# A change to a kernel

A Trainium2 kernel in raw Bass. Each change is traced through the code before it is run; then its result is given, and at the end why.

## The inputs

From the reference program:

~~~python
kernel_name = 'mk_flamingo_gated_d1_seqx_r8_3669c9'
~~~

The reference program's inputs, by name, type and shape:

~~~text
x: float32 [32, 128, 128]
ctx_1024: float32 [32, 120, 128]
mask_SxS2_ik0: int32 [128, 120]
g_xattn: float32 [1]
g_ffn: float32 [1]
L0_xattn_Wq: float32 [128, 128]
L0_xattn_bq: float32 [128]
L0_xattn_Wk: float32 [128, 128]
L0_xattn_bk: float32 [128]
L0_xattn_Wv: float32 [128, 128]
L0_xattn_bv: float32 [128]
L0_xattn_Wo: float32 [128, 128]
L0_xattn_bo: float32 [128]
L0_ffn_gate_w: float32 [128, 8]
L0_ffn_gate_b: float32 [8]
L0_ffn_w1: float32 [8, 128, 512]
L0_ffn_b1: float32 [8, 512]
L0_ffn_w2: float32 [8, 512, 128]
L0_ffn_b2: float32 [8, 128]
~~~

## The kernel

This version passes the check below. Parts that the changes do not touch are left out, as marked.

~~~python
from contextlib import ExitStack
import concourse.bass as bass
from concourse import mybir
F32 = mybir.dt.float32
F32R = mybir.dt.float32r
I32 = mybir.dt.int32
U32 = mybir.dt.uint32
ALU = mybir.AluOpType
ACT = mybir.ActivationFunctionType
AX_X = mybir.AxisListType.X
B, LQ, D = 32, 128, 128
LK = 120
NH, DK = 16, 8
NE, FF = 8, 512
NC = FF // 128
GB = 4
NG = B // GB
HG = 4
NHG = NH // HG
NP = GB * NHG
TOK = GB * LQ
KEYS = GB * LK
EPS = 1e-5
MASKED = -1e30
NR = GB * NG + 6
EXTRAS = {0: (("V", 0), ("C", 1)), 1: (("K", 1), ("PROJ", -1)),
          2: (("Z", 1), ("Q", 1)), 3: (("Z2", -1), ("GATE", -1))}
FIRST = ("C", "K", "Z", "Q", "V")
SB = (5, 1, 2)
NB = len(SB)
SB0 = [sum(SB[:b]) for b in range(NB)]
LAST = [SB0[b] + SB[b] for b in range(NB)]
TS = 256
TH = TS // 128
FULL = [(2 * n * TOK - NE * (TS - 1)) // TS for n in LAST[:-1]]
HS = 128
SINGLES = NE + 1
PAIRED = ((2 * NG * TOK + NE * (HS - 1)) // HS - SINGLES + 1) // 2
NTB = [n - b for n, b in zip(FULL + [PAIRED], [0] + FULL)] + [SINGLES]
UNIT = [TS] * NB + [HS]
NPH = len(NTB)
NTM = max(NTB)
CAP = NG * TOK
NJ = CAP // TS
ROWS = NE * CAP + NE * TS
W_B1 = FF + NC * D
W_B2 = W_B1 + NC
WROW = W_B2 + D
NW = 4
NZ = 6
ROUTE_1, ROUTE = 4, 17
R_COUNT = 10
R_POS = 13
NTAB = 13
ZW, Z_TOK, Z_EXP = D + 4, D, D + 1
NYO = 10
NDP = NYO + 4
TRASH = 2 + NDP * TS
UB = GB // 2
NU = B // UB
NYG = 6
NPT = 8
ZROW = 8 * ZW
NIT = 48
LEAD = TH + 1
OPENING = ((-2, (0, 1)), (-1, (2,)))
CA = NC // TH
PAIRS = 4
DRAIN_PAIRS = {32: 4, 33: 3, 34: 3, 35: 2, 36: 2, 37: 2}
NEVER = 10 ** 6
def tile_order():
    pairs = NTB[NB - 1]
    run = -(-pairs // ((SINGLES + 1) // 2))
    order, single = [(b, i) for b in range(NB - 1) for i in range(NTB[b])], 0
    for i in range(pairs):
        order.append((NB - 1, i))
        if i % run == run - 1:
            two = range(single, min(single + 2, SINGLES))
            order += [(NB, c) for c in two]
            single += len(two)
    return order + [(NB, c) for c in range(single, SINGLES)]
TILES = tile_order()
NT = len(TILES)
def halves(n):
    return UNIT[TILES[n][0]] // HS
HALF = [(n, r) for n in range(NT) for r in range(halves(n))]
NH2 = len(HALF)
HALF0 = [HALF.index((n, 0)) for n in range(NT)] + [NH2]
SUBS = 2 * (NH2 + TH)
def round_plan():
    subs, k, j = {}, B, 0
    while j < SUBS and k < NR:
        n = 2 * DRAIN_PAIRS.get(k, PAIRS)
        subs[k] = list(range(j, min(j + n, SUBS)))
        j, k = j + n, k + 1
    return subs
PLAN = round_plan()
OPEN = B - 1
ROUND_OF = {j: k for k, js in PLAN.items() for j in js}
PLANNED = len(ROUND_OF)
FIRST_SUB = min(PLAN, default=B)
LAST_U = min(NHG * (FIRST_SUB - 1) + 1, NHG * B - 1)
STEPS = [o[0] for o in OPENING] + list(range(SUBS // 2))
STEP = {i: m for m, i in enumerate(STEPS)}
def rows_in(i):
    if i < 0:
        return dict(OPENING)[i]
    return (i + LEAD,) if i + LEAD < NH2 else ()
def rows_out(i):
    return i - TH if i >= TH else None
def chunks(i):
    n, r = HALF[i]
    each = NC // halves(n)
    return range(r * each, (r + 1) * each)
ZT_THROUGH = [sum(1 for i in STEPS[:m + 1] if rows_in(i)) for m in range(len(STEPS))]
YO_THROUGH = [sum(1 for i in STEPS[:m + 1] if rows_out(i) is not None) for m in range(len(STEPS))]
H_THROUGH = [sum(len(chunks(i)) for i in range(a + 1)) for a in range(NH2)]
STEP_OF_ROWS = {q: m for m, i in enumerate(STEPS) for q in rows_in(i)}
def late_u(a):
    return a % 2 == 0
def in_u(n):
    return n % 2 == 1 and n <= LAST_U
def prior_t(n):
    return max([m for m in range(max(n - 3, 0), n) if in_u(m) == in_u(n)], default=-1)
def sb_of(F):
    return max(b for b in range(NB) if SB0[b] <= F)
def entries_of(k):
    G, p = divmod(k, GB)
    found = []
    for one in EXTRAS[p]:
        F = G + one[1] if one else -1
        if one and (0 < F if one[0] in FIRST else 0 <= F) and F < NG:
            found.append((one[0], F))
        else:
            found.append(None)
    if p == 1 and not found[0] and 0 <= G - 2 < NG:
        found[0] = ("RANK", G - 2)
    return found
def riding(F):
    return ("RANK", F) not in ENTRY
def entry_order():
    order = [(name, 0) for name in FIRST]
    for k in range(NR):
        order += [key for key in entries_of(k) if key]
    return {key: n for n, key in enumerate(order)}
ENTRY = entry_order()
def rank_with(k):
    G, p = divmod(k + 1, GB)
    return G - 2 if p == 1 and 0 <= G - 2 < NG and riding(G - 2) else None
def at(group, per_group, k):
    return group * per_group + k
def wait(eng, sem, value):
    if value > 0:
        eng.wait_ge(sem, value)
def build(nc, x, ctx, mask, g_x, g_f, wq, bq, wk, bk, wv, bv, wo, bo, gate_w, gate_b, w1, b1, w2, b2,
          ident, sel, iota, hmask, out):
    with ExitStack() as es:
        def sb(name, shape, dt=F32):
            return es.enter_context(nc.sbuf_tensor(name, shape, dt))
        def ps(name):
            return es.enter_context(nc.psum_tensor(name, [128, 512], F32))
        def sem(name):
            return es.enter_context(nc.semaphore(name))
        zs = nc.dram_tensor("zs", [ROWS, ZW], F32, kind="Internal").ap()
        res = nc.dram_tensor("res", [TRASH + 2 * B * LQ, D], F32, kind="Internal").ap()
        wpk = nc.dram_tensor("wpk", [NE, 128, WROW], F32, kind="Internal").ap()
        b2d = nc.dram_tensor("b2d", [NE, D], F32, kind="Internal").ap()
        X = sb("X", [128, B, D])
        ctx_sb = sb("ctx_sb", [LK, B, D])
        I = sb("I", [128, 128])
        I_r = sb("I_r", [128, 128], F32R)
        iota_sb = sb("iota_sb", [128, NE])
        it_i = sb("it_i", [128, NIT], I32)
        it = sb("it", [128, NIT])
        tok_i = sb("tok_i", [128, B], I32)
        tokf = sb("tokf", [128, B])
        tri_i = sb("tri_i", [128, 128], I32)
        tri = sb("tri", [128, 128], F32R)
        zero = sb("zero", [128, ZROW])
        one_f = sb("one_f", [128, 128])
        jt = sb("jt", [128, NJ])
        odd8 = sb("odd8", [128, NE])
        ones = sb("ones", [128, 128], F32R)
        ebase = sb("ebase", [128, NE])
        upto = sb("upto", [128, NE, NE])
        hm = sb("hm", [128, HG])
        mbias = sb("mbias", [128, LK])
        mb_r = sb("mb_r", [128, LK], F32R)
        mask_i = sb("mask_i", [128, LK], I32)
        mtmp = sb("mtmp", [128, 4])
        gx = sb("gx", [128, 1])
        gf = sb("gf", [128, 1])
        tx = sb("tx", [128, 1])
        tf = sb("tf", [128, 1])
        wq_sb = sb("wq_sb", [128, NHG, 32])
        wk_sb = sb("wk_sb", [128, NHG, 32])
        bq_raw = sb("bq_raw", [128, NHG])
        bk_raw = sb("bk_raw", [128, NHG])
        bqn = sb("bqn", [128, 1])
        bkn = sb("bkn", [128, 1])
        wv_sb = sb("wv_sb", [128, D])
        bv_sb = sb("bv_sb", [128, 1])
        bvb = sb("bvb", [128, 128])
        wo_sb = sb("wo_sb", [128, D])
        bo_sb = sb("bo_sb", [128, D])
        wg_sb = sb("wg_sb", [128, NE])
        bg_sb = sb("bg_sb", [128, NE])
        b2_sb = sb("b2_sb", [128, NE])
        b2t = sb("b2t", [NE, D])
        eps4 = sb("eps4", [128, GB])
        mhalf4 = sb("mhalf4", [128, GB])
        stat1 = sb("stat1", [128, GB, 6])
        mv1 = sb("mv1", [128, NG, GB, 2])
        rstd1 = sb("rstd1", [128, NG, 2, GB])
        stat2 = sb("stat2", [128, GB, 6])
        mv2 = sb("mv2", [128, GB, 2])
        rstd2 = sb("rstd2", [128, 2, GB])
        z1 = sb("z1", [128, GB, D])
        z2 = sb("z2", [128, 2, GB, ZW])
        z1T = sb("z1T", [128, TOK])
        cT = sb("cT", [128, KEYS])
        Q = sb("Q", [128, 2, TOK])
        Kb = sb("Kb", [128, 2, HG, KEYS])
        Kt = sb("Kt", [128, KEYS])
        Vm = sb("Vm", [LK, 2, GB * HG, NHG * (32 + DK)])
        oneV = sb("oneV", [LK, NHG, 32])
        nmax = sb("nmax", [128, 4, HG])
        P = sb("P", [128, 4, HG, LK])
        PT = sb("PT", [LK, NPT, HG * LQ])
        orec = sb("orec", [128, LQ])
        OT = sb("OT", [128, 2, TOK])
        xb = sb("xb", [128, GB, D])
        z2T = sb("z2T", [128, TOK])
        gs = sb("gs", [128, GB, NE])
        tot = sb("tot", [128, NE])
        top = sb("top", [128, GB, 8])
        idx = sb("idx", [128, GB, 8], U32)
        idxf = sb("idxf", [128, GB, 2])
        diff = sb("diff", [128, GB])
        ediff = sb("ediff", [128, GB])
        esum = sb("esum", [128, GB])
        prec = sb("prec", [128, GB])
        pw = sb("pw", [128, NG, 2, GB])
        hot = sb("hot", [128, NG, 2, GB, NE])
        Mh = sb("Mh", [128, GB, NE], F32R)
        CU = sb("CU", [128, B + 1, NE], F32R)
        pe8 = sb("pe8", [128, GB, NE])
        pm = sb("pm", [128, 2, GB, NE])
        posf = sb("posf", [128, NG, 2, GB])
        posu = sb("posu", [128, NG, 2, GB], U32)
        tcmp = sb("tcmp", [128, NE, NJ])
        nt8 = sb("nt8", [128, NE])
        all8 = sb("all8", [128, NE])
        g8 = sb("g8", [128, NE])
        st8 = sb("st8", [128, NE])
        left8 = sb("left8", [128, NE])
        used = sb("used", [128, NE + 1])
        first = sb("first", [128, NPH])
        tend = sb("tend", [128, NE, NE])
        end8 = sb("end8", [128, NE])
        icmp = sb("icmp", [128, NTM, NE])
        imul = sb("imul", [128, NTM, NE])
        exf = sb("exf", [128, NPH, NTM])
        stf = sb("stf", [128, NTM])
        rowa = sb("rowa", [128, NTM])
        rowt = sb("rowt", [128, NTM])
        tab = sb("tab", [128, NPH, 2, NTM], I32)
        wbuf = sb("wbuf", [128, NW, WROW])
        zin = sb("zin", [128, NZ, TH, ZW])
        zT = sb("zT", [128, 2, TS])
        H = sb("H", [128, 2, NC, TS])
        yo = sb("yo", [128, NYO, TH, D])
        dpos = sb("dpos", [128, NDP, TH], U32)
        dsum = sb("dsum", [128, NDP, TH])
        own_i = sb("own_i", [128, NDP * TH], I32)
        own = sb("own", [128, NDP, TH])
        yg = sb("yg", [128, NYG, UB, 2, D])
        spare = sb("spare", [128, 1])
        Sb = [ps(f"S{g}") for g in range(NHG)]
        Tb = ps("T")
        Eb = ps("E")
# ... lines 282 to 329 left out
        scat = [sem(f"scat{r}") for r in range(2)]
        w_in = [sem(f"w_in{r}") for r in range(NW)]
        z_in = [sem(f"z_in{r}") for r in range(NZ)]
        zt_done = sem("zt_done")
# ... lines 334 to 337 left out
        dsum_done = sem("dsum_done")
        y_out = [sem(f"y_out{r}") for r in range(NYO)]
        yg_in = [sem(f"yg_in{r}") for r in range(NYG)]
        comb_first = sem("comb_first")
# ... lines 342 to 344 left out
        N_FIRST = 16 * 5
        N_CONST = 16 * 9
        N_WPK = 16 * (NE + 3)
        X_PARTS = ((GB, 2 * GB), (2 * GB, B))
        C_PARTS = ((0, GB), (GB, 2 * GB), (2 * GB, B))
        def group_x(G):
            return X[:, G * GB:(G + 1) * GB, :]
        def batch_x(G, i):
            return X[:, G * GB + i, :]
        def bank(*key):
            return Sb[ENTRY[key]] if ENTRY[key] < NHG else Eb
        def ranked(eng, F):
            if riding(F):
                eng.wait_ge(rank_read, sum(1 for f in range(F + 1) if riding(f)))
            else:
                freed(eng, "RANK", F)
        def ready(eng, *key):
            eng.wait_ge(e_ready, ENTRY[key] + 1)
        def freed(eng, *key):
            eng.wait_ge(e_free, ENTRY[key] + 1)
        def copied(eng, n):
            if n >= 0 and n % NHG >= 2:
                eng.wait_ge(pt_act, 2 * (n // NHG) + n % NHG - 1)
            elif n >= 0:
                eng.wait_ge(pt_dve, 2 * (n // NHG) + n % NHG + 1)
        def t_bank(n):
            return Ub if in_u(n) else Tb
        def u_bank(a):
            return Tb if late_u(a) else Ub
        def y_bank(m):
            return Sb[m % 2]
        def sent(r, n):
            return 16 * sum(halves(m) for m in range(r, n, NYO))
        def stored(eng):
            for r in range(NYO):
                wait(eng, y_out[r], sent(r, NT))
        def table_ready(eng, ph):
            eng.wait_ge(table_step, NTAB * (ph + 1))
        def zt_part(q):
            return zT[:, q // 2 % 2, q % 2 * HS:q % 2 * HS + HS]
        def h_part(q):
            return slice(q % 2 * HS, q % 2 * HS + HS)
        def unit_x(u):
            return X[:, u * UB:(u + 1) * UB, :]
        @block.sync
        def _(sp):
# ... lines 391 to 421 left out
            def load_w(n):
                ph, i = TILES[n]
                wait(sp, yo_done, HALF0[max(n - NW + 1, 0)])
                if i == 0:
                    table_ready(sp, ph)
                e = sp.value_load(tab[0:1, ph, 1, i:i + 1], min_val=0, max_val=NE - 1)
                sp.dma_start(wbuf[:, n % NW, :], wpk[bass.ds(e, 1)].squeeze(0)).then_inc(w_in[n % NW], 16)
            def load_z(n):
                ph, i = TILES[n]
                if i == 0:
                    table_ready(sp, ph)
                    for q in range(2):
                        sp.wait_ge(scat[q], 16 * 2 * GB * ((LAST[min(ph, NB - 1)] + 1 - q) // 2))
                if n >= NZ:
                    sp.wait_ge(zt_done, ZT_THROUGH[STEP_OF_ROWS[HALF0[n - NZ + 1] - 1]])
                row = sp.value_load(tab[0:1, ph, 0, i:i + 1], min_val=0, max_val=ROWS - UNIT[ph])
                sp.dma_start(zin[:, n % NZ, 0:halves(n), :], zs[bass.ds(row, UNIT[ph])].rearrange("(h p) d -> p h d", p=128)
                             ).then_inc(z_in[n % NZ], 16)
            def load_results(u):
                if u >= NYG:
                    sp.wait_ge(comb_done, u - NYG + 1)
                sp.dma_start(yg[:, u % NYG, :, :, :].rearrange("p i k d -> p (i k) d"),
                             res[TRASH:].rearrange("(p c) d -> p c d", p=LQ)[:, 2 * UB * u:2 * UB * (u + 1), :]
                             ).then_inc(yg_in[u % NYG], 16)
            def result(u):
                sp.wait_ge(comb_done, u + 1)
                sp.dma_start(out[u * UB:(u + 1) * UB].rearrange("b q d -> q b d"), unit_x(u)).then_inc(out_done, 16)
            sp.wait_ge(wpk_done, N_WPK)
            w_next = z_next = 0
            for n in range(NT):
                ahead = FULL[-1] if ROUND_OF.get(2 * HALF0[n + 1] - 1, NEVER) <= GB * (NG + 1) + 1 else NT
                while z_next < min(n + NZ, ahead) or w_next < min(n + NW, ahead):
                    if z_next < min(n + NZ, ahead):
                        load_z(z_next)
                        z_next += 1
                    if w_next < min(n + NW, ahead):
                        load_w(w_next)
                        w_next += 1
# ... lines 460 to 468 left out
        def _(pe):
            mm = nc.tensor.matmul
            def entry(*key):
                if ENTRY[key] >= len(FIRST):
                    pe.wait_ge(e_free, ENTRY[key])
                return bank(*key)
            def z_entry(G):
                a = entry("Z", G)
                pe.wait_ge(z1_done, G + 1)
                for i in range(GB):
                    last = nc.tensor.transpose(a[:, i * LQ:(i + 1) * LQ], z1[:, i, :], I[:])
                last.then_inc(e_ready, 1)
            def c_entry(G):
                a = entry("C", G)
                pe.wait_ge(in_ctx[min(G, 2)], 16)
                for i in range(GB):
                    last = nc.tensor.transpose(a[:, i * LK:(i + 1) * LK], ctx_sb[:, G * GB + i, :], I[0:LK, 0:LK])
                last.then_inc(e_ready, 1)
            def k_entry(G):
                a = entry("K", G)
                freed(pe, "C", G)
                mm(a[:, 0:KEYS], wk_sb[:].rearrange("p g r -> p (g r)"), cT[:], start=True, stop=True).then_inc(e_ready, 1)
            def q_entry(G):
                a = entry("Q", G)
                freed(pe, "Z", G)
                mm(a[:], wq_sb[:].rearrange("p g r -> p (g r)"), z1T[:], start=True, stop=True).then_inc(e_ready, 1)
            def v_entry(G):
                a = entry("V", G)
                freed(pe, "C", G)
                for i in range(GB):
                    last = mm(a[0:LK, i * D:(i + 1) * D], cT[:, i * LK:(i + 1) * LK], wv_sb[:], start=True, stop=True)
                last.then_inc(e_ready, 1)
            def add_mask(n):
                if n < NHG:
                    freed(pe, FIRST[n], 0)
                else:
                    pe.wait_ge(s_free, n - NHG + 1)
                mm(Sb[n % NHG][:, 0:HG * LK].rearrange("p (j k) -> p j k", j=HG), I_r[:],
                   mb_r[:].unsqueeze(1).broadcast_to((128, HG, LK)), start=True, stop=False)
            def scores(k):
                G, i = divmod(k, GB)
                if i == 0:
                    freed(pe, "Q", G)
                    pe.wait_ge(kb_done, G + 1)
                    pe.wait_ge(kb_first, 1)
                for g in range(NHG):
                    r = slice(32 * g, 32 * g + 32)
                    mm(Sb[g][:, 0:HG * LK].rearrange("p (j k) -> p j k", j=HG), Q[r, G % 2, i * LQ:(i + 1) * LQ],
                       Kb[r, G % 2, :, i * LK:(i + 1) * LK], start=False, stop=True,
                       tile_position=(32 * g, 0)).then_inc(s_ready, 1)
            def transposes(n):
                pe.wait_ge(s_free, n + 1)
                copied(pe, prior_t(n))
                for j in range(HG):
                    last = nc.tensor.transpose(t_bank(n)[0:LK, j * LQ:(j + 1) * LQ], P[:, n % 4, j, :], I[:])
                last.then_inc(t_ready, 1)
            def values(k):
                G, i = divmod(k, GB)
                copied(pe, NHG * k + 1)
                copied(pe, NHG * k + NHG - 1)
                if i == 0:
                    freed(pe, "V", G)
                pe.wait_ge(o_free, k + 1)
                for g in range(NHG):
                    for j in range(HG):
                        mm(Ob[32 * j:32 * j + 32, 0:LQ], Vm[:, G % 2, i * HG + j, 32 * g:32 * g + 32],
                           PT[:, (NHG * k + g) % NPT, j * LQ:(j + 1) * LQ],
                           start=(g == 0), stop=(g == NHG - 1), tile_position=(0, 32 * j))
            def sums(k):
                for g in range(NHG):
                    for j in range(HG):
                        last = mm(Ob[32 * j:32 * j + 32, LQ:2 * LQ], oneV[:, g, :],
                                  PT[:, (NHG * k + g) % NPT, j * LQ:(j + 1) * LQ],
                                  start=(g == 0), stop=(g == NHG - 1), tile_position=(0, 32 * j))
                F = rank_with(k)
                if F is not None:
                    last = ranks(F, Ob[:, 2 * LQ:512])
                last.then_inc(pv_done, 1)
            def proj_entry(G):
                a = entry("PROJ", G)
                pe.wait_ge(o_free, at(G, GB, GB) + 1)
                for i in range(GB):
                    last = mm(a[:, i * D:(i + 1) * D], OT[:, G % 2, i * LQ:(i + 1) * LQ], wo_sb[:], start=True, stop=True)
                last.then_inc(e_ready, 1)
            def z2_entry(F):
                a = entry("Z2", F)
                pe.wait_ge(z2_done, F + 1)
                for i in range(GB):
                    last = nc.tensor.transpose(a[:, i * LQ:(i + 1) * LQ], z2[:, F % 2, i, 0:D], I[:])
                last.then_inc(e_ready, 1)
            def gate_entry(F):
                a = entry("GATE", F)
                freed(pe, "Z2", F)
                for i in range(GB):
                    last = mm(a[:, i * NE:(i + 1) * NE], z2T[:, i * LQ:(i + 1) * LQ], wg_sb[:], start=True, stop=True)
                last.then_inc(e_ready, 1)
            def ranks(F, a):
                c0 = F * GB
                pe.wait_ge(route_step, at(F, ROUTE, R_COUNT))
                mm(a[:, 0:GB * NE], tri[:], Mh[:].rearrange("p i e -> p (i e)"), start=True, stop=False)
                last = mm(a[:, 0:GB * NE], ones[:], CU[:, c0:c0 + GB, :].rearrange("p i e -> p (i e)"), start=False,
                          stop=True)
                if F + 1 in LAST:
                    last = mm(a[:, GB * NE:(GB + 1) * NE], ones[:], CU[:, c0 + GB, :], start=True, stop=True)
                return last
            def rank_entry(F):
                a = entry("RANK", F)
                ranks(F, a).then_inc(e_ready, 1)
            entries = {"Z": z_entry, "C": c_entry, "K": k_entry, "Q": q_entry, "V": v_entry, "PROJ": proj_entry,
                       "Z2": z2_entry, "GATE": gate_entry, "RANK": rank_entry}
            def first_product(a):
                n, r = HALF[a]
                pe.wait_ge(w_in[n % NW], 16 * (n // NW + 1))
                pe.wait_ge(zt_done, ZT_THROUGH[STEP_OF_ROWS[HALF0[n + 1] - 1]])
                if a >= 2:
# ... lines 584 to 590 left out
                for c, h in enumerate(chunks(a)):
                    last = mm(u_bank(a)[:, c * w:(c + 1) * w], wbuf[:, n % NW, h * 128:(h + 1) * 128],
                              rows, start=True, stop=True)
                last.then_inc(u_ready, 1)
            def y_step(i):
# ... lines 596 to 603 left out
                if q is not None:
                    n = HALF[q][0]
                    pe.wait_ge(h_done, H_THROUGH[HALF0[n + 1] - 1])
                    for c in range(NC):
                        last = mm(y[:, 2 * 128:3 * 128], H[:, q // 2 % 2, c, h_part(q)],
                                  wbuf[:, n % NW, FF + c * D:FF + (c + 1) * D], start=(c == 0), stop=(c == NC - 1))
                for q in rows_in(i):
                    n, h = HALF[q]
# ... lines 612 to 615 left out
            def pair(keys):
                for j in keys:
                    i, q = divmod(j, 2)
                    if q == 1:
                        y_step(i)
                    elif i < NH2:
                        first_product(i)
# ... lines 623 to 668 left out
        def _(act):
            def exps(n):
                act.wait_ge(max_done, n + 1)
                wait(act, t_ready, n - 3)
                a = Sb[n % NHG]
                for j in range(HG):
                    ins = nc.scalar.activation(P[:, n % 4, j, :], a[:, j * LK:(j + 1) * LK], ACT.Exp,
                                               bias=nmax[:, n % 4, j:j + 1])
                ins.then_inc(s_free, 1)
            def copy_pt(n):
                act.wait_ge(t_ready, n + 1)
                wait(act, pv_done, n // NHG - 1)
                nc.scalar.copy(PT[:, n % NPT, :], t_bank(n)[0:LK, :]).then_inc(pt_act, 1)
# ... lines 682 to 706 left out
            def hidden(a):
                n = HALF[a][0]
                act.wait_ge(u_ready, a + 1)
                q = (HALF0[n + 1] - 1 if halves(n) == TH else a) - 2 * TH
                if q >= 0:
                    act.wait_ge(y_ready, STEP[q + TH] + 1)
                w = halves(n) * HS
                for c, h in enumerate(chunks(a)):
                    half = H[:, a // 2 % 2, h, :] if halves(n) == TH else H[:, a // 2 % 2, h, h_part(a)]
                    nc.scalar.activation(half, u_bank(a)[:, c * w:(c + 1) * w], ACT.Relu,
                                         bias=wbuf[:, n % NW, W_B1 + h:W_B1 + h + 1]).then_inc(h_done, 1)
            def pair(keys):
                for j in keys:
                    if j % 2 == 0 and j // 2 < NH2:
                        hidden(j // 2)
# ... lines 722 to 770 left out
        def _(pool):
            def rstd(mv, r, done, G):
                nc.gpsimd.tensor_tensor(r[:, 0, :], mv[:, :, 1], eps4[:], ALU.add).then_inc(done, 1)
                pool.wait_ge(done, at(G, 2, 1))
                nc.gpsimd.tensor_tensor(r[:, 1, :], r[:, 0, :], mhalf4[:], ALU.pow).then_inc(done, 1)
            def normalise(dst, G, mv, r, done, r_done, batches=range(GB)):
                pool.wait_ge(r_done, at(G, 2, 2))
                for i in batches:
                    ins = nc.gpsimd.tensor_scalar(dst[:, i, :], batch_x(G, i), mv[:, i, 0:1], r[:, 1, i:i + 1],
                                                  ALU.subtract, ALU.mult)
                if batches[-1] == GB - 1:
                    ins.then_inc(done, 1)
            def masked_keys(G, heads):
                if heads[0] == 0:
                    freed(pool, "K", G)
                    if G >= 2:
                        pool.wait_ge(s_ready, NP * (G - 1))
                for j in heads:
                    ins = nc.gpsimd.tensor_scalar(Kb[:, G % 2, j, :], Kt[:], hm[:, j:j + 1], None, ALU.mult)
                if heads[-1] == HG - 1:
                    ins.then_inc(kb_done, 1)
            def residual_base(G):
                if G >= 1:
                    freed(pool, "PROJ", G - 1)
                nc.gpsimd.tensor_tensor(xb[:], group_x(G), bo_sb[:].unsqueeze(1).broadcast_to((128, GB, D)),
                                        ALU.add).then_inc(xb_done, 1)
            def behind_sums(k):
                if 1 <= k <= B:
                    pool.wait_ge(pv_done, k)
# ... lines 800 to 812 left out
            def scatter_out(i):
                q = rows_out(i)
                if q is None:
                    return
                n, h = HALF[q]
                pool.wait_ge(yo_done, q + 1)
                nc.gpsimd.indirect_dma_start(
                    out=res, out_offset=bass.IndirectOffsetOnAxis(ap=dpos[:, n % NDP, h:h + 1], axis=0),
                    in_=yo[:, n % NYO, h, :], in_offset=None).then_inc(y_out[n % NYO], 16)
            def half(F, n):
                if 0 <= F < NG - 1:
                    scatter(F, n, 2 * GB)
            def queries(G, batches):
                if 2 <= G < NG:
                    normalise(z1, G, mv1[:, G], rstd1[:, G], z1_done, rstd1_done, batches)
            def keys(G, j):
                if G < NG:
                    masked_keys(G, (j,))
            def rows(F):
                if 0 <= F < NG:
                    pool.wait_ge(ln2_step, at(F, 2, 2))
                    rstd(mv2[:], rstd2[:], rstd2_done, F)
                    if F >= 2:
                        pool.wait_ge(scat[F % 2], 16 * 2 * GB * (F // 2))
                    normalise(z2[:, F % 2, :, 0:D], F, mv2[:], rstd2[:], z2_done, rstd2_done)
# ... lines 838 to 888 left out
            nc.gpsimd.iota(tok_i[:], pattern=[[2, B]], base=TRASH, channel_multiplier=2 * B)
            nc.gpsimd.iota(own_i[:], pattern=[[128, NDP * TH]], base=2, channel_multiplier=1).then_inc(prep_pool, 1)
            nc.gpsimd.memset(zero[:], 0.0).then_inc(prep_pool, 1)
            nc.gpsimd.memset(CU[:, 0, :].bitcast(F32), 0.0)
# ... lines 893 to 915 left out
        def _(dve):
            v = nc.vector
            def apart():
                v.memset(spare[0:1, :], 0.0)
            def stats(stat, mv, G, step):
                wait(dve, step, at(G, 2, 0))
                for i in range(GB):
                    ins = v.bn_stats(stat[:, i, :], batch_x(G, i))
                ins.then_inc(step, 1)
                dve.wait_ge(step, at(G, 2, 1))
                apart()
                for i in range(GB):
                    ins = v.bn_aggr(mv[:, i, :], stat[:, i, :])
                ins.then_inc(step, 1)
            def row_max(n):
                dve.wait_ge(s_ready, n + 1)
                if n >= 4:
                    dve.wait_ge(s_free, n - 3)
                v.tensor_reduce(nmax[:, n % 4, :], Sb[n % NHG][:, 0:HG * LK].rearrange("p (j k) -> p j k", j=HG),
                                AX_X, ALU.max, negate=True).then_inc(max_done, 1)
            def copy_pt(n):
                dve.wait_ge(t_ready, n + 1)
                wait(dve, pv_done, n // NHG - 1)
                v.tensor_copy(PT[:, n % NPT, :], t_bank(n)[0:LK, :]).then_inc(pt_dve, 1)
            def slots(F, a):
                ins = v.tensor_tensor(pe8[:], a[:, 0:GB * NE].rearrange("p (i e) -> p i e", i=GB),
                                      ebase[:].unsqueeze(1).broadcast_to((128, GB, NE)), ALU.add)
                if F + 1 in LAST:
                    ins = v.tensor_scalar(tot[:], a[:, GB * NE:(GB + 1) * NE],
                                          float(-HS if F + 1 == NG else 1 - TS), None, ALU.add)
                return ins
            def unload(k):
                dve.wait_ge(pv_done, k + 1)
                G, i = divmod(k, GB)
                v.reciprocal(orec[:], Ob[:, LQ:2 * LQ]).then_inc(orec_done, 1)
                F = rank_with(k)
                if F is not None:
                    slots(F, Ob[:, 2 * LQ:512]).then_inc(rank_read, 1)
                dve.wait_ge(orec_done, k + 1)
                if i == 0 and G >= 2:
                    ready(dve, "PROJ", G - 2)
                v.tensor_tensor(OT[:, G % 2, i * LQ:(i + 1) * LQ], Ob[:, 0:LQ], orec[:], ALU.mult).then_inc(o_free, 1)
            def residual(G):
                ready(dve, "PROJ", G)
                dve.wait_ge(xb_done, G + 1)
                v.tensor_tensor(group_x(G), bank("PROJ", G)[:].rearrange("p (i d) -> p i d", i=GB), xb[:],
                                ALU.add).then_inc(e_free, 1)
            def route(F, part):
                count = [(0, 0, ROUTE_1, R_COUNT, R_COUNT, R_POS)[part]]
                def then(ins, needed=True):
                    count[0] += 1
                    ins.then_inc(route_step, 1)
                    if needed:
                        dve.wait_ge(route_step, at(F, ROUTE, count[0]))
# ... lines 970 to 1018 left out
            def table(b, part):
                nt = NTB[b]
                count = [(0, 5, 9)[part]]
                def then(ins, needed=True):
                    count[0] += 1
                    ins.then_inc(table_step, 1)
                    if needed:
                        dve.wait_ge(table_step, NTAB * b + count[0])
                if part == 0:
                    if b < NB:
                        ranked(dve, LAST[b] - 1)
                        v.tensor_tensor(tcmp[:], jt[:].unsqueeze(1).broadcast_to((128, NE, NJ)),
# ... lines 1031 to 1034 left out
                    else:
                        v.scalar_tensor_tensor(odd8[:], all8[:], float(TS), tot[:], ALU.mult, ALU.subtract).then_inc(tot_read, 1)
                        dve.wait_ge(tot_read, NB + 1)
                        v.tensor_scalar(odd8[:], odd8[:], float(HS), None, ALU.is_lt).then_inc(tot_read, 1)
                        dve.wait_ge(tot_read, NB + 2)
                        then(v.scalar_tensor_tensor(all8[:], all8[:], 2.0, odd8[:], ALU.mult, ALU.add))
                    then(v.tensor_tensor(nt8[:], all8[:], used[:, 0:NE], ALU.subtract), False)
# ... lines 1042 to 1053 left out
                else:
                    then(v.scalar_tensor_tensor(rowa[:, 0:nt], exf[:, b, 0:nt], float(CAP // UNIT[b]), it[:, 0:nt], ALU.mult, ALU.add))
                    v.tensor_scalar(tab[:, b, 1, 0:nt], exf[:, b, 0:nt], float(NE - 1), None, ALU.min)
                    then(v.scalar_tensor_tensor(rowt[:, 0:nt], rowa[:, 0:nt], first[:, b:b + 1], stf[:, 0:nt], ALU.add,
                                                ALU.subtract))
                    then(v.tensor_scalar(tab[:, b, 0, 0:nt], rowt[:, 0:nt], float(UNIT[b]), float(ROWS - UNIT[b]), ALU.mult,
                                         ALU.min), False)
                    then(v.tensor_tensor(st8[:], end8[:], nt8[:], ALU.subtract))
                    assert count[0] == NTAB
                    if b < NB:
                        def kept(ins, n):
                            ins.then_inc(used_step, 1)
                            dve.wait_ge(used_step, 4 * b + n)
                        kept(v.tensor_scalar(left8[:], st8[:], -1.0, float(nt), ALU.mult, ALU.add), 1)
                        kept(v.scalar_tensor_tensor(left8[:], left8[:], 0.0, nt8[:], ALU.max, ALU.min), 2)
                        kept(v.tensor_tensor(used[:, 0:NE], used[:, 0:NE], left8[:], ALU.add), 3)
                        if b < NB - 1:
                            kept(v.tensor_scalar(first[:, b + 1:b + 2], used[:, 0:1], 1.0, None, ALU.add), 4)
                        else:
                            kept(v.tensor_scalar(used[:, 0:NE], used[:, 0:NE], float(TH), None, ALU.mult), 4)
                            kept(v.tensor_scalar(first[:, NB:NB + 1], used[:, 0:1], float(TH), None, ALU.add), 5)
            def y_step(i):
                m = STEP[i]
# ... lines 1077 to 1079 left out
                if rows:
                    n, h = HALF[rows[-1]]
                    hs = halves(n)
                    if rows[0] == HALF0[n]:
                        b, c = TILES[n]
                        v.scalar_tensor_tensor(dsum[:, n % NDP, 0:hs], zin[:, n % NZ, 0:hs, Z_EXP], exf[:, b, c:c + 1],
                                               zin[:, n % NZ, 0:hs, Z_TOK], ALU.not_equal, ALU.add).then_inc(dsum_done, 1)
                    if h == hs - 1:
                        dve.wait_ge(dsum_done, n + 1)
                        v.tensor_tensor(dpos[:, n % NDP, 0:hs], dsum[:, n % NDP, 0:hs], own[:, n % NDP, 0:hs], ALU.max)
                    if rows[0] >= 2 * TH:
                        dve.wait_ge(u_ready, HALF0[HALF[rows[-1] - 2 * TH][0] + 1])
                    if len(rows) == 2:
                        ins = v.tensor_copy(zT[:, rows[0] // 2 % 2, :], y[:, 2 * 128:4 * 128])
                    else:
# ... lines 1095 to 1097 left out
                if q is not None:
                    n, h = HALF[q]
                    wait(dve, y_out[n % NYO], sent(n % NYO, n))
                    v.tensor_tensor(yo[:, n % NYO, h, :], y[:, 2 * 128:3 * 128], wbuf[:, n % NW, W_B2:WROW],
                                    ALU.add).then_inc(yo_done, 1)
            def step(keys):
                for j in keys:
                    if j % 2:
                        y_step(j // 2)
            def combine(u):
                for i in range(u * UB, (u + 1) * UB):
                    G, r = divmod(i, GB)
                    dve.wait_ge(yg_in[u % NYG], 16 * (u // NYG + 1))
                    v.scalar_tensor_tensor(batch_x(G, r), yg[:, u % NYG, i % UB, 0, :], pw[:, G, 0, r:r + 1], batch_x(G, r),
                                           ALU.mult, ALU.add).then_inc(comb_first, 1)
                dve.wait_ge(comb_first, UB * (u + 1))
                dve.wait_ge(weighed, u + 1)
                v.tensor_tensor(unit_x(u), unit_x(u), yg[:, u % NYG, :, 1, :], ALU.add).then_inc(comb_done, 1)
            done = [0]
            def made(ins, needed=True):
                done[0] += 1
                ins.then_inc(prep_dve, 1)
                if needed:
                    dve.wait_ge(prep_dve, done[0])
# ... lines 1122 to 1229 left out
            for j in range(PLANNED, SUBS):
                step([j])
                if j % 2 and j // 2 - PLANNED // 2 < 3:
                    table(NB, j // 2 - PLANNED // 2)
            for u in range(NU):
                combine(u)
def kernel(x, ctx_1024, mask_SxS2_ik0, g_xattn, g_ffn, L0_xattn_Wq, L0_xattn_bq, L0_xattn_Wk, L0_xattn_bk,
# ... lines 1237 to 1243 left out
    def stacked(w):
        return np.ascontiguousarray(np.transpose(np.asarray(w)[rows], (2, 0, 1)))
    def stacked_bias(b):
        return np.ascontiguousarray(np.asarray(b)[rows].T)
# ... lines 1248 to 1267 left out
    for name, v in arrays.items():
        named[f"in_{name}"] = v
        args.append(nc.dram_tensor(f"in_{name}", v.shape, mybir.dt.from_np(v.dtype), kind="ExternalInput").ap())
    out = nc.dram_tensor("out_0", (B, LQ, D), F32, kind="ExternalOutput").ap()
# ... lines 1272 to 1275 left out
~~~

## The check

Each version is built for the chip and then run in the instruction-level simulator with its race detector on. The run must end, and the outputs must be finite and agree with the reference within bounds. A version can fail by a data race, a semaphore race, a deadlock, NaN or inf, wrong values, a read of memory that it has not written, or a refusal by the build. The simulator fills memory that was never written with NaN and refuses most reads of bytes that still belong to an earlier tile. The race detector takes semaphore waits and drains, with what follows from them, as order. Queue order serves between TensorE's matmuls and transposes, except in the row-tile case below; on another engine it does not order a compute instruction's write after an earlier compute instruction's read, whatever the distance. It also counts as data races, when nothing orders them, two engines on one PSUM bank and 32-partition quadrant, reads included; two matmuls from different row tiles of one tiling mode into one bank and quadrant; and two Pool instructions in which different Q7 cores both read or both write the same 16 partitions, the cores being counted from each operand's start partition. A wait on an engine's compute instruction covers its earlier compute instructions. Most reads of SBUF or PSUM bytes last written under another tensor's name are refused, padding included.

## Change 1, to the kernel above

~~~diff
--- before.py
+++ after.py
@@ -46,7 +46,7 @@
 W_B1 = FF + NC * D
 W_B2 = W_B1 + NC
 WROW = W_B2 + D
-NW = 4
+NW = 6
 NZ = 6
 ROUTE_1, ROUTE = 4, 17
 R_COUNT = 10
@@ -54,7 +54,7 @@
 NTAB = 13
 ZW, Z_TOK, Z_EXP = D + 4, D, D + 1
 NYO = 10
-NDP = NYO + 4
+NDP = NYO + 6
 TRASH = 2 + NDP * TS
 UB = GB // 2
 NU = B // UB
@@ -69,16 +69,7 @@
 DRAIN_PAIRS = {32: 4, 33: 3, 34: 3, 35: 2, 36: 2, 37: 2}
 NEVER = 10 ** 6
 def tile_order():
-    pairs = NTB[NB - 1]
-    run = -(-pairs // ((SINGLES + 1) // 2))
-    order, single = [(b, i) for b in range(NB - 1) for i in range(NTB[b])], 0
-    for i in range(pairs):
-        order.append((NB - 1, i))
-        if i % run == run - 1:
-            two = range(single, min(single + 2, SINGLES))
-            order += [(NB, c) for c in two]
-            single += len(two)
-    return order + [(NB, c) for c in range(single, SINGLES)]
+    return [(b, i) for b in range(NPH) for i in range(NTB[b])]
 TILES = tile_order()
 NT = len(TILES)
 def halves(n):
~~~

### Trace

**Step 1. The diff, hunk by hunk.**
- `NW = 4` becomes 6: `wbuf` shape, the `w_in` list, every `n % NW` slot, `16 * (n // NW + 1)`, and `load_w`'s wait on `yo_done` and its lookahead.
- `NDP = NYO + 4` becomes `NYO + 6` = 16: `dpos`, `dsum`, `own_i`, `own`, `TRASH`, the size of `res`, and the iota base of `tok_i`.
- `tile_order` becomes plain phase order: `TILES`, `HALF`, `HALF0`, the halves' parity, and everything indexed through them.

**Step 2. Constants.** `LAST` = [5,6,8]. `FULL` = [3080//256, 4104//256] = [12,16]. `PAIRED` = (71-9+1)//2 = 31. `NTB` = [12,4,15,9], so `NT` = 40. Pair tiles 0..30 hold halves 0..61, and singles 31..39 hold halves 62..70, so `NH2` = 71 and `SUBS` = 146. The old order had the same tile set. The plan gives 8+6+6+4+4+4 = 32 sub-steps, so `PLANNED` = 32, all inside tiles whose order is unchanged.

**Step 3. Does SBUF still hold everything?** Floats per partition:
- `X` through `oneV`: 24935.
- `nmax` through `tab`: 10150, making 35085.
- `wbuf`: 6*1156 = 6936, making 42021.
- `zin` 1584, `zT` 512, `H` 2048, `yo` 2560, the four 32-wide position tensors 128, `yg` 3072, `spare` 1, making 51926.

That is 207704 bytes. Rounding each small tensor up to 32 bytes adds about 456, making 208160. The Trainium skill's SBUF page gives about 208 KiB usable. About 4.7 KB stays free. Lines 282 to 329 are left out; none of the printed allocations exceeds the limit.

**Step 4. Weight slot reuse.** `load_w(n)` waits for `yo_done >= HALF0[max(n-5,0)]`.
- n = 0..5: value 0, six fresh slots.
- n = 16: `HALF0[11]` = 22, all halves of tile 10, whose slot 10 % 6 = 4 equals 16 % 6.
- n = 39: `HALF0[34]` = 65, which includes half 64 of tile 33, the previous owner of slot 3.

The last reader is DVE's add of `wbuf[:, n % NW, W_B2:WROW]`, which carries `yo_done`; the PE products and ACT bias precede it through `y` and `h_done`. The PE's `pe.wait_ge(w_in[n % NW], 16 * (n // NW + 1))` uses the same modulus, and load n+6 is issued only after tile n was consumed, so two loads never share one semaphore in flight. Closed.

**Step 5. Can the SP queue block itself?** Iteration n ends with z and w loaded through n+5. `load_w(n+5)` waits for the outputs of tile n-1. In the tightest region, singles, the output of half q falls in step q+2, which also takes in rows q+5, tile n+4. Both `load_z(n+4)` and w through n+1 are issued earlier. No cycle. `load_z(n+5)` waits only for tile n-1's rows, at step q-3.

**Step 6. Do the table waits block?** For n <= 7, `ahead` is 16, and n+6 reaches at most 13. At n = 11 the queue asks for z(16), waiting for table 2; z(15) and w(15) came before it. w(15) waits for `yo_done` 20, an output in step 21. Could table 2 lie behind that? Part of `table` and its calls is left out, but the planned rounds end at step 15, needing only z(9) and w(7), which are already issued. If table 2 ends with those rounds, as the guard at round 37 indicates, it waits for nothing in SP. The z side waited for this table at n = 11 before too. Table 3 is built after steps 16, 17 and 18 by the tail loop; tile 31 first asks for it at n = 26. Rows of tile 31 enter at step 59, well after it in DVE order.

**Step 7. Does parity survive?** Pairs start at even halves 0..60, so `q // 2 % 2` gives each pair one `zT` buffer. Singles begin at even half 62.
- Row 62 writes `zT` buffer 1, part 0. The last user is tile 29, halves 58 and 59. DVE waits `u_ready >= HALF0[30]` = 60; `first_product(59)` precedes `y_step(59)` on the PE. Closed.
- Row 66 waits `u_ready >= 63`, covering half 62, the same part.
- `hidden(62)` has q = 58 and waits `y_ready >= STEP[60] + 1`, so `H` buffer 1, part 0 is free. `hidden(63)` waits for step 61.
- The final half 70 waits for 66 in the same part of the same buffer.

Banks alternate by a's parity, and each half's product fills 512 columns either way. No bank assignment changes.

**Step 8. `dpos` reuse, with nine singles in a row.** The write for tile n' happens at step q'-3, before that step's output. The last DVE output then is half q'-6, with its wait `y_out[n % NYO] >= sent(...)`.
- n' = 37, q' = 68: last output half 62, tile 31, which waited for tile 21's scatter. The slot 37 % 16 = 5 was last used by tile 21. Exactly enough.
- n' = 36, q' = 67: half 61, tile 30, waited for tile 20; the former owner is 20. Enough.
- n' = 39, q' = 70: half 64, tile 33, waited for 23; the owner is 23. Enough.
- n' = 31, q' = 62: half 56, tile 28, waited for 18; only 15 is needed.
- n' = 16, q' = 33: half 27, tile 13, waited for 3; only 0 is needed.

So 16 is the needed depth. With 14, tile 37 would overwrite 23's entry. The changed constant matches the changed order. `dsum` is read before a later `dsum_done` wait on DVE, which covers its reuse.

**Step 9. Trash rows.** `own_i` has 32 columns, values 2 to 2+31*128+127 = 4097, and `TRASH` = 4098. They do not overlap real rows. Tile n' scatters after its `yo_done`; DVE had earlier waited, at tile n'-6, for tile n'-16. Two scatters to the same trash row are ordered. Token rows reach 4098+8191 = 12289, exact in fp32. `res[TRASH:]` still has 8192 rows, so the rearrange with p = 128 holds.

**Step 10. `zin` and `yo`.** `load_z(39)` waits for rows of tile 33, half 66-2 = 64, at step 61. `dsum` reads `zin` ahead of the `zT` copy on DVE. The `yo` slot waits on `sent`, recomputed from `halves`. Both follow the new order. Phase 3 still waits for all scatters through `LAST[min(ph, NB - 1)]`.

**Step 11. Values.** Each tile's expert and row come from its (phase, index) pair in `tab` and `exf`, not from its place in the order. The row set processed is unchanged, and each token choice writes its own row of `res`; `stored` covers all tiles. Sums in the output do not change order.

**Step 12. Weighing.** The riskiest access is DVE's `dpos` write for single tiles 36 to 39, closed by `wait(dve, y_out[n % NYO], sent(n % NYO, n))` at exact distance 16. Space is the second risk, with under 5 KiB left. Left-out lines of `y_step`, `first_product` and `table` remain unseen. No fault follows from the printed lines, so the forecast is a pass.

Verdict before the run: it passes the check (chance of passing: 88 in 100).

### Result

The version passed the check. It also gave the right result on a Trainium2 chip.

## Why change 1 passed

A near version failed with a data race:

~~~text
RaceCondition: Single-core race (core 0)
WRITE(dpos) without proper synchronization with prior op READ(dpos) that updates y_out0 to 80, but this WRITE only waited on y_out0 >= 64.
Prior Instruction I-7121 :  PL DMACopy out=[dt.float32@res_set:[[128, 11778], [1, 128]]] in=[dt.float32@yo_set:[[2560, 128], [1, 128]], dt.uint32@dpos_set+12:[[28, 128], [1, 1]], R[Pool_last_index_7119]] queue=qPoolDynamic mode=Copy oob_is_err=True cce_op=AluOpType.bypass single_packet=False ant_dge_precooked=False  update:S[y_out0]+=16
[cut]
~~~

From that version to this one:

~~~diff
--- before.py
+++ after.py
@@ -47,5 +47,5 @@
 W_B2 = W_B1 + NC
 WROW = W_B2 + D
-NW = 4
+NW = 6
 NZ = 6
 ROUTE_1, ROUTE = 4, 17
@@ -55,5 +55,5 @@
 ZW, Z_TOK, Z_EXP = D + 4, D, D + 1
 NYO = 10
-NDP = NYO + 4
+NDP = NYO + 6
 TRASH = 2 + NDP * TS
 UB = GB // 2
~~~

The likeliest break is `dpos` reuse, because the new order puts nine one-half tiles in a row. Tile n's entry goes to slot `n % NDP`. It may be rewritten only after the old owner's Pool scatter has read it. The code supplies that order only indirectly, through `wait(dve, y_out[n % NYO], sent(n % NYO, n))`, in a step that writes `dpos` first.

Single half q is taken in at step q-3, when the last finished output is half q-6. Tiles 36, 37, 38 and 39 are therefore covered through tiles 20, 21, 22 and 23. With `NDP = NYO + 6` = 16, these are exactly the old owners.

With 14 slots, tile 34 (half 65) rewrites slot 6, owned by tile 20. The last output then is half 59 of tile 29, which waited only for tile 19. For `y_out[0]` the last wait was tile 20's own, `sent(0, 20)` = 64. Tile 20's first scatter raises it to 80, and tile 30 waits for 96 only after the write.

The message matches: `dpos_set+12` is slot 6, half 0, row pitch 28 is 14 × 2, and the counts are 80 against 64. The rule comes from code and message: a `dpos` write must wait for the completion of the scatter that read the slot.

The trace in hindsight. Step 8 decided it: outputs lag the single rows by six halves, ten `yo` slots lie behind that, and 16 is the exact depth. Its remark that 14 slots let tile 37 overwrite tile 23's entry is sound, though the reported pair fits an earlier case, tile 34 over tile 20. The space sum in step 3 recounts to 207704 bytes before rounding, and the result settles the doubt about the left-out allocations. Step 6 leaned on partly hidden `table` calls, and steps 7 and 8 on partly hidden `y_step` and `first_product`. The pass shows no hang and no race there.

To carry over. When a tile order change places more small tiles in succession, recount in tiles how far the last completion wait trails each slot rewrite, and compare that with the ring depth at the last tiles.
